# A change to a kernel

A Trainium2 kernel in raw Bass. Each change is traced through the code before it is run; then its result is given, and at the end why.

## The inputs

The reference program's inputs, by name, type and shape:

~~~text
L0_attn_x: float32 [4, 512, 512]
L0_attn_Wq: float32 [512, 2048]
L0_attn_Wk: float32 [512, 2048]
L0_attn_Wv: float32 [512, 2048]
L0_attn_Wproj: float32 [2048, 512]
L0_attn_q_rms_w: float32 [128]
L0_attn_k_rms_w: float32 [128]
L0_attn_subln_w: float32 [128]
L0_ffn_w_router: float32 [512, 8]
L0_ffn_w_fc: float32 [8, 512, 512]
L0_ffn_w_proj: float32 [8, 512, 512]
~~~

## The kernel

This version passes the check below. Parts that the changes do not touch are left out, as marked.

~~~python
from contextlib import ExitStack
import numpy as np
import concourse.bass as bass
from concourse import mybir
dt = mybir.dt
F32, F32R = dt.float32, dt.float32r
ALU = mybir.AluOpType
# ... lines 8 to 13 stand in the diff
NT = B * T // P
TB = T // P
CT = C // P
HG = 4
NHG = H // HG
GW = HG * D
# ... lines 20 to 22 left out
F = 512
# ... lines 24 to 35 left out
RAW = 8
W_ROUNDS = NHG * CT
YB = 4
def proj_block(s):
# ... lines 40 to 45 stand in the diff
    return ap.rearrange("o p c -> (o p) c")
def attention_phase(nc, sem, x_t, w_all, qk_w, consts, y_scratch, ident, w_raw, w_hi, w_lo, early_loaded, subln_d, subln, yn,
# ... lines 48 to 54 stand in the diff
            return ctx.enter_context(nc.sbuf_tensor(name, shape, dtype))
        slopes = sb("slopes", [P, HG])
# ... lines 57 to 70 left out
        ysq = sb("ysq", [P, HG, D + 1])
        kn = sb("kn", [P, GW])
        q_store = sb("q_store", [P, GW + P])
# ... lines 74 to 77 left out
        prob_t = sb("prob_t", [P, T])
# ... lines 79 to 81 left out
        k_r, q_r, y_r = small[:, 24:28], small[:, 28:32], small[:, 32:36]
# ... lines 83 to 86 left out
        k_ps, q_ps, v_ps = ps("k_ps"), ps("q_ps"), ps("v_ps")
        kt_ps, qt_ps = ps("kt_ps"), out_first
        score_ps, prob_ps, y_ps = ps("score_ps"), ps("prob_ps"), ps("y_ps")
        const_loaded = sem("const_loaded")
# ... lines 91 to 96 left out
        k_squared, q_squared, y_squared = sem("k_squared"), sem("q_squared"), sem("y_squared")
        k_summed, q_summed, y_summed = sem("k_summed"), sem("q_summed"), sem("y_summed")
        k_rstd, q_rstd, y_rstd = sem("k_rstd"), sem("q_rstd"), sem("y_rstd")
        k_normed, q_normed, y_normed = sem("k_normed"), sem("q_normed"), sem("y_normed")
        k_turned, q_turned = sem("k_turned"), sem("q_turned")
        k_rounded, q_rounded = sem("k_rounded"), sem("q_rounded")
        k_ready, q_ready, v_ready = sem("k_ready"), sem("q_ready"), sem("v_ready")
        scored, logits_ready, probs_ready = sem("scored"), sem("logits_ready"), sem("probs_ready")
        probs_turned, prob_t_ready = sem("probs_turned"), sem("prob_t_ready")
        y_done = sem("y_done")
        k_first_kept = sem("k_first_kept")
        y_stored = [sem("y_stored0"), sem("y_stored1")]
        set_up, scale_set, biases_set = sem("set_up"), sem("scale_set"), sem("biases_set")
# ... lines 110 to 113 left out
        its = NHG * B
        def w_block(group_parity, m, c):
            return group_parity * 3 * CT + m * CT + c
        def raw_block(it, m):
            return ((it + 1) % 2) * CT + m
# ... lines 119 to 125 stand in the diff
        def _(sp):
            for b in range(2):
                sp.nop(nofuse=True).then_inc(y_stored[b], 16)
            first = w_all[0:CT, :, :].rearrange("c p (m j) -> m p c j", m=3)
            sp.dma_start(x_raw[:, 0, :], x_t[0]).then_inc(x_loaded[0], 16)
            for m, at in FIRST[0:2]:
                if m == 1:
                    for c in range(CT):
                        sp.dma_start(w_raw[:, at + c, :], first[m][:, c, :]).then_inc(k_first[c], 16)
                else:
                    sp.dma_start(w_raw[:, at:at + CT, :], first[m]).then_inc(w_first[m], 16)
            sp.dma_start(ident[:, :], ident_d).then_inc(const_loaded, 16)
            sp.dma_start(qkw[:, :], qk_w).then_inc(const_loaded, 16)
            sp.dma_start(slopes[:, :], slopes_d).then_inc(const_loaded, 16)
            sp.wait_ge(w_ready, CT)
            sp.dma_start(w_raw[:, 0:CT, :], first[2]).then_inc(w_first[2], 16)
            sp.dma_start(x_raw[:, 1, :], x_t[1]).then_inc(x_loaded[1], 16)
            sp.dma_start(dist[:, :], dist_d).then_inc(dist_loaded, 16)
            sp.dma_start(subln[:, :], subln_d).then_inc(early_loaded, 16)
# ... lines 145 to 150 stand in the diff
                             rows_of(w_all[bass.ds(it + CT, 1), :, :])).then_inc(w_loaded, 16)
                for i in range(TB):
                    if last:
                        sp.wait_ge(w_ready, last_it * 3 + 3 * CT + i)
# ... lines 155 to 168 stand in the diff
                        .then_inc(x_cleared, 16)
                    sp.dma_start(y_slots[n] if last else rows_of(y_slots[bass.ds(n, 1), :, :]), zeros_d)\
# ... lines 171 to 173 left out
            left = SPARE_TILE + 1 - its * TB * X_CLEARED
            sp.dma_start(x_slots[:, its * TB * X_CLEARED:, :], zeros_d.unsqueeze(1).to_broadcast([P, left, C]))\
                .then_inc(x_cleared, 16)
# ... lines 177 to 192 stand in the diff
            def round_k(parity, i, count):
                act.wait_ge(k_turned, count)
                nc.scalar.activation(
                    kt_hi[:, bass.ds(parity, 1), :, i * P:(i + 1) * P].rearrange("p a h t -> p (a h) t"),
                    kt_ps[:, :].rearrange("p (h t) -> p h t", h=HG), ACT.Copy).then_inc(k_rounded, 1)
            def round_q(i, count):
                act.wait_ge(q_turned, count)
                out = qt_first if i == 0 else qt_hi[:, :, :]
                nc.scalar.activation(out, qt_ps[:, :].rearrange("p (h t) -> p h t", h=HG),
                                     ACT.Copy, scale=q_scale[:, 0:1]).then_inc(q_rounded, 1)
            def keep_v(parity, i, count):
                act.wait_ge(v_projected, count)
                nc.scalar.activation(one(vs[:, bass.ds(parity, 1), i, :]), v_ps[:, :], ACT.Copy)\
                    .then_inc(v_ready, 1)
            def round_first(m, at, first=0, last=CT):
                for c in range(first, last):
# ... lines 209 to 212 left out
                    nc.scalar.activation(w_hi[:, w_block(0, m, c), :], w_raw[:, at + c, :], ACT.Copy)\
# ... lines 214 to 220 stand in the diff
                    .then_inc(wp_rounded, 1)
            act.wait_ge(set_up, 1)
            for sq in (ksq, qsq):
                nc.scalar.activation(sq[:, :, D], half[:, :], ACT.Copy, scale=-2 * EPS).then_inc(set_up, 1)
# ... lines 225 to 235 left out
            round_q(0, 1)
# ... lines 237 to 243 stand in the diff
                    width = P * (i + 1)
                    nxt, nxt_i = (it % 2, i + 1) if i < TB - 1 else ((it + 1) % 2, 0)
                    ahead = not (last and i == TB - 1)
                    def softmax(h):
                        act.wait_ge(logits_ready, n * HG + h + 1)
                        nc.scalar.activation(prob[:, 0:width], logit[:, 0:width], ACT.Exp, scale=-1.0,
# ... lines 250 to 252 left out
                    def keep_prob_t(h):
                        act.wait_ge(probs_turned, n * HG + h + 1)
                        nc.scalar.activation(prob_t[:, 0:width], prob_ps[:, 0:width], ACT.Copy)\
                            .then_inc(prob_t_ready, 1)
                    softmax(0)
# ... lines 258 to 264 stand in the diff
                        round_y(1)
# ... lines 266 to 268 left out
                    if ahead:
                        square(qsq, q_ps, q_projected, n + 2, q_squared)
# ... lines 271 to 275 left out
                    if i < 3:
                        act.wait_ge(w_loaded, it * 16 + 16)
                        nc.scalar.activation(
                            one(w_hi[:, bass.ds(w_block((it // CT + 1) % 2, i, it % CT), 1), :]),
                            one(w_raw[:, bass.ds(raw_block(it, i), 1), :]), ACT.Copy).then_inc(w_rounded, 1)
# ... lines 281 to 298 left out
                        round_last(3)
# ... lines 300 to 306 stand in the diff
        @block.gpsimd
        def _(pool):
            def rstd(ms, r, summed, ready, count):
                pool.wait_ge(summed, count)
                nc.gpsimd.tensor_tensor(r, ms, half[:, :], ALU.pow).then_inc(ready, 1)
            def rstd_y(count):
# ... lines 313 to 322 left out
            pool.wait_ge(set_up, 5)
# ... lines 324 to 329 left out
        def _(dve):
            def heads(ap):
                return ap.rearrange("p (h d) -> p h d", h=HG)
            def row_means(sq, ms, squared, count, done):
                dve.wait_ge(squared, count)
                nc.vector.tensor_reduce(ms, sq[:, :, :], AX.X, ALU.add).then_inc(done, 1)
            def normalise(out, src, r, ready, count, done):
# ... lines 337 to 342 stand in the diff
                                        ALU.subtract).then_inc(x_ready, 1)
            def split_q(i, count):
                dve.wait_ge(q_rounded, count)
                if i == 0:
                    dve.nop(nofuse=True).then_inc(q_ready, 1)
# ... lines 348 to 351 left out
            def keep_first_k(count):
                dve.wait_ge(k_rounded, count)
                nc.vector.tensor_copy(kt_first[:, :, :].rearrange("p h t -> p (h t)"), kt_ps[:, :]).then_inc(k_first_kept, 1)
            def split_k(parity, i, count):
                dve.wait_ge(k_rounded, count)
# ... lines 357 to 391 left out
            def set_biases():
# ... lines 393 to 396 left out
                dve.nop(nofuse=True)
            def next_biases(hg):
                dve.wait_ge(logits_ready, (hg + 1) * B * TB * HG)
                for h in range(HG):
                    nc.vector.tensor_scalar(bias[:, h, :], bias[:, h, :], GROUP_SLOPE, None, ALU.mult)\
# ... lines 402 to 410 stand in the diff
                blk = proj_block((NHG - 1) * HG + h)
                nc.vector.tensor_tensor(w_lo[:, blk, :], w_raw[:, last_block[h], :], w_hi[:, blk, :],
                                        ALU.subtract).then_inc(wp_ready, 1)
            def body(hg, b, last):
                it = hg * B + b
                for i in range(TB):
# ... lines 417 to 420 left out
                    def logits(h):
                        dve.wait_ge(scored, n * HG + h + 1)
                        dve.nop(nofuse=True)
                        nc.vector.tensor_tensor_reduce(
                            out=logit[:, 0:width], in0=score_ps[:, 0:width],
                            in1=bias[:, h, T - width:T], scale=1.0, scalar=3e38,
                            op0=ALU.add, op1=ALU.min, accum_out=least[:, h:h + 1]).then_inc(logits_ready, 1)
# ... lines 428 to 444 stand in the diff
                    if ahead:
                        row_means(qsq, q_ms, q_squared, n + 2, q_summed)
                    logits(2)
                    if ahead:
                        normalise(qn[:, :], q_ps, q_r, q_rstd, n + 2, q_normed)
# ... lines 450 to 460 left out
                    if i < 3:
                        dve.wait_ge(w_rounded, it * 3 + 3 * CT + i + 1)
                        blk = w_block((hg + 1) % 2, i, b)
                        nc.vector.tensor_tensor(
                            one(w_lo[:, bass.ds(blk, 1), :]), one(w_raw[:, bass.ds(raw_block(it, i), 1), :]),
                            one(w_hi[:, bass.ds(blk, 1), :]), ALU.subtract).then_inc(w_ready, 1)
# ... lines 467 to 472 left out
                body(NHG - 1, b, False)
# ... lines 474 to 480 stand in the diff
                for s in range(first, last):
                    c, part = divmod(s, 3)
                    xs = (x_hi, x_hi, x_lo)[part][:, x_buf, c * P:(c + 1) * P]
                    ws = one((w_hi, w_lo, w_hi)[part][:, bass.ds(w_block(parity, m, c), 1), :])
                    mm = nc.tensor.matmul(out[:, :], xs, ws, start=(s == 0), stop=(s == 3 * CT - 1))
                return mm
            def turn(out, src, done):
                for h in range(HG):
                    mm = nc.tensor.transpose(out[:, h * P:(h + 1) * P], src[:, h * D:(h + 1) * D], ident[:, :])
                mm.then_inc(done, 1)
            def keep_busy(n):
                for _ in range(n):
                    nc.tensor.matmul(v_ps[:, 0:P], logit[:, 0:P], logit[:, 0:P], start=True, stop=True)
            def project_first(s, out, first=0, last=CT):
                for c in range(first, last):
                    pe.wait_ge(w_ready, s * CT + c + 1)
                    mm = project(out, FIRST[s][0], 0, 0, 3 * c, 3 * c + 3)
# ... lines 498 to 500 left out
            pe.wait_ge(set_up, 5)
# ... lines 502 to 504 left out
            project_first(0, k_ps, 1, 4).then_inc(k_projected, 1)
            keep_busy(6)
            project_first(1, q_ps).then_inc(q_projected, 1)
            pe.wait_ge(const_loaded, 48)
            pe.wait_ge(k_normed, 1)
            turn(kt_ps, kn, k_turned)
            project_first(2, v_ps, 0, 2)
# ... lines 512 to 522 stand in the diff
                    pe.wait_ge(wp_ready, HG)
                for h in range(HG):
                    for part in range(3):
                        ys = (yt_hi, yt_hi, yt_lo)[part][:, g, h * P:(h + 1) * P]
                        ws = (w_hi, w_lo, w_hi)[part][:, proj_block(g * HG + h), :]
                        mm = nc.tensor.matmul(out_first[:, :], ys, ws, start=(g == h == part == 0),
                                              stop=(g == NHG - 1 and h == HG - 1 and part == 2))
                return mm
            def body(it, last):
                for i in range(TB):
# ... lines 533 to 538 left out
                    def score(h):
# ... lines 540 to 543 left out
                        for part in range(3):
                            qs = (qt_hi, qt_hi, qt_lo)[part][:, h, :]
                            keys = one((kt_hi, kt_lo, kt_hi)[part][:, bass.ds(now, 1), h, 0:width])
                            mm = nc.tensor.matmul(score_ps[:, 0:width], qs, keys, start=(part == 0), stop=(part == 2))
                        mm.then_inc(scored, 1)
                    def turn_probs(h):
                        pe.wait_ge(probs_ready, n * HG + h + 1)
                        for j in range(i + 1):
                            mm = nc.tensor.transpose(prob_ps[:, j * P:(j + 1) * P], prob[:, j * P:(j + 1) * P],
                                                     ident[:, :])
                        mm.then_inc(probs_turned, 1)
                    def attend(h):
# ... lines 556 to 562 stand in the diff
                    if i == 0:
# ... lines 564 to 568 left out
                    if ahead:
                        pe.wait_ge(x_ready, n + 2)
# ... lines 571 to 581 stand in the diff
                        project(q_ps, 0, xb, wp).then_inc(q_projected, 1)
                    pe.wait_ge(v_ready, n + 1)
                    pe.wait_ge(y_normed, n + 1)
# ... lines 585 to 628 left out
def before_step(s, limit):
    return isinstance(s, int) and s < limit
def mixture_phase(nc, sem, y_scratch, subln, out_first, seam, wait_for_y, x_d, w_router, route_consts, w_experts,
                   x1_now, slot_now, x_cleared, zeros, slots_x, slots_g, slots_y, y_cleared, out_d, tables, shared):
    ident, w_raw, w_hi, w_lo, x1, slot, we_split, raw_loaded, dispatched, gates_sent = shared
    end_i, n_tiles, bases, owner, from_tile, tables_known = tables
    y_turned, yt_rounded, yt_ready, projected, wp_loaded, wp_rounded, wp_ready, y_loaded = seam
    ctx = ExitStack()
    with ctx:
        def sb(name, shape, dtype=F32):
            return ctx.enter_context(nc.sbuf_tensor(name, shape, dtype))
        w_r = sb("w_r", [P, CT, E])
        before = sb("before", [P, P])
        experts = sb("experts", [P, E])
        run = sb("run", [P, E])
        y_raw = sb("y_raw", [P, 2, NHG, GW])
        yt_hi = sb("yt_hi", [P, NHG, GW], F32R)
        yt_lo = sb("yt_lo", [P, NHG, GW], F32R)
# ... lines 647 to 651 left out
        rstd = sb("rstd", [P, 1])
# ... lines 653 to 658 stand in the diff
        floors = sb("floors", [P, E * NT])
# ... lines 660 to 697 left out
        turn_ps = [ps(f"turn_ps{g}") for g in range(NHG)]
        out_ps = [out_first, ps("out_ps1")]
        x1_ps, router_ps = ps("x1_ps"), ps("router_ps")
        rank_ps, total_ps = router_ps[:, E:2 * E], router_ps[:, 2 * E:3 * E]
        const_loaded, table_step = sem("p_const_loaded"), sem("table_step")
        x_loaded = [sem("xn_loaded0"), sem("xn_loaded1")]
        set_up = sem("p_set_up")
        summed, stats_done = sem("res_summed"), sem("stats_done")
# ... lines 706 to 711 stand in the diff
        next_ready, picked, slot_summed = sem("next_ready"), sem("picked"), sem("slot_summed")
        run_noted, head_step, head_known = sem("run_noted"), sem("head_step"), sem("head_known")
        turns_step = sem("turns_step")
# ... lines 715 to 721 stand in the diff
        def tile_of(tiles, t):
# ... lines 723 to 731 stand in the diff
            load_y(2, 0)
            load_x(1, 1)
            sp.dma_start(w_r[:, :, :], w_router.rearrange("(c p) e -> p c e", p=P)).then_inc(const_loaded, 16)
            for dst, src in zip((before, experts, run, floors, tiles), route_consts):
                sp.dma_start(dst[:, :], src).then_inc(const_loaded, 16)
            def step(s, b, h):
                if not before_step(s, 1) and not (isinstance(s, int) and s == NT - 2):
                    sp.wait_ge(y_turned, s * NHG + NHG)
# ... lines 740 to 742 left out
                if not before_step(s, 1):
                    sp.wait_ge(summed, s)
                    sp.nop(nofuse=True)
                    load_x(s + 1, 1 - b)
            sp.wait_ge(set_up, 5)
# ... lines 748 to 756 stand in the diff
                nc.scalar.activation(x1_t[:, :], x1_ps[:, :], ACT.Copy).then_inc(x1_t_ready, 1)
                out = x1[:, t, :] if isinstance(t, int) else one(x1[:, bass.ds(t, 1), :])
                nc.scalar.activation(out, x1_now[:, b, :], ACT.Copy).then_inc(x1_kept, 1)
            def second_weight(t, b):
                act.wait_ge(gap_ready, t + 1)
                act.wait_ge(gates_ready, t + 1)
                src = gap[:, t:t + 1] if isinstance(t, int) else gap[:, bass.ds(t, 1)]
# ... lines 764 to 770 stand in the diff
                        keep_x1(s - 1, 1 - b)
            token_steps(act, step)
            return second_weight, keep_x1
        def route_gpsimd(pool):
            def load_head(m, raw):
                if m == raw == 0:
                    pool.wait_ge(head_known, 2)
                    pool.wait_ge(y_turned, 2 * NHG)
                e = pool.value_load(turn_i[0:1, 0:1], min_val=0, max_val=E - 1)
                src = rows_of(w_experts[bass.ds(e, 1), :, m * CT * F:(m + 1) * CT * F])\
                    .rearrange("p (c f) -> p c f", c=CT)
                at = expert_block(0) + m * CT
                dst = w_raw[:, m * CT:(m + 1) * CT, :] if raw else w_hi[:, at:at + CT, :]
                pool.dma_start(dst, src).then_inc(we_loaded[m], 16)
            def load_second_raw():
                pool.wait_ge(we_split, CT + FT)
                e = pool.value_load(turn_i[0:1, 1:2], min_val=0, max_val=E - 1)
                src = rows_of(w_experts[bass.ds(e, 1), :, :])
# ... lines 789 to 811 left out
            def step(s, b, h):
# ... lines 813 to 822 left out
                if isinstance(s, int) and s == NT - 2:
                    load_second_raw()
            pool.wait_ge(set_up, 5)
            pool.wait_ge(g_cleared, 16)
            pool.wait_ge(x_cleared, 16 * (NHG * NT + 1))
# ... lines 828 to 836 stand in the diff
                dve.wait_ge(x_loaded[b], loaded)
# ... lines 838 to 841 left out
                dve.nop(nofuse=True)
                nc.vector.bn_aggr(mean_var[:, :], stats[:, :]).then_inc(var_ready, 1)
            def layernorm(t, b, sent):
# ... lines 845 to 850 left out
                nc.vector.tensor_scalar(x1_now[:, b, :], res[:, :], mean_var[:, 0:1], rstd[:, 0:1],
                                        ALU.subtract, ALU.mult).then_inc(x1_ready, 1)
            def choose(t):
# ... lines 854 to 871 left out
            def gates(t, b):
                dve.wait_ge(second_ready, t + 1)
                nc.vector.tensor_scalar(either[:, :], second[:, b:b + 1], 1.0, None, ALU.add).then_inc(either_ready, 1)
                dve.wait_ge(either_ready, t + 1)
                nc.vector.reciprocal(gate_now[:, b, 0:1], either[:, :]).then_inc(first_share, 1)
                dve.wait_ge(first_share, t + 1)
                nc.vector.tensor_tensor(gate_now[:, b, 1:2], second[:, b:b + 1], gate_now[:, b, 0:1], ALU.mult)\
                    .then_inc(gates_ready, 1)
# ... lines 880 to 935 left out
            def slot_tables(square_second, split_second):
# ... lines 937 to 964 left out
            dve.nop(nofuse=True).then_inc(gates_ready, 2)
            nc.vector.memset(half[:, :], -0.5).then_inc(set_up, 1)
            nc.vector.memset(eps[:, :], EPS).then_inc(set_up, 1)
            nc.vector.memset(ones[:, :], 1.0).then_inc(set_up, 1)
            nc.vector.memset(ones_b[:, :], 1.0).then_inc(set_up, 1)
            nc.vector.memset(zeros[:, :], 0.0).then_inc(set_up, 1)
            def step(s, b, h):
                if isinstance(s, int) and s == 1:
# ... lines 973 to 1007 stand in the diff
                        ys = (yt_hi, yt_hi, yt_lo)[part][:, g, h * P:(h + 1) * P]
                        ws = (w_hi, w_lo, w_hi)[part][:, proj_block(g * HG + h), :]
                        mm = nc.tensor.matmul(out_ps[b][:, :], ys, ws, start=(g == h == part == 0),
                                              stop=(g == NHG - 1 and h == HG - 1 and part == 2))
                return mm
            def keep_busy(out, n):
                for c in range(n):
                    nc.tensor.transpose(out[:, 0:P], ident[:, :], ident[:, :])
            def turn_x1(t, b):
                pe.wait_ge(x1_ready, t + 1)
                for c in range(CT):
                    mm = nc.tensor.transpose(x1_ps[:, c * P:(c + 1) * P], x1_now[:, b, c * P:(c + 1) * P], ident[:, :])
                mm.then_inc(x1_turned, 1)
            def route(t):
                pe.wait_ge(x1_t_ready, t + 1)
                for c in range(CT):
                    mm = nc.tensor.matmul(router_ps[:, 0:E], x1_t[:, c * P:(c + 1) * P], w_r[:, c, :],
                                          start=(c == 0), stop=(c == CT - 1))
                mm.then_inc(routed, 1)
            def rank(t):
                pe.wait_ge(both_ready, t + 1)
# ... lines 1029 to 1055 stand in the diff
        gs = sb("gs", [P, YB])
        beyond = sb("beyond", [P, 2 * NT, E - 1])
# ... lines 1058 to 1228 left out
        def slots_scalar(act, second_weight, keep_x1):
# ... lines 1230 to 1270 left out
            for t in range(NT):
# ... lines 1272 to 1278 stand in the diff
                op.then_inc(table_done, 1)
                dve.wait_ge(table_done, steps[0])
            nc.vector.memset(end_half[:, :], -0.5).then_inc(end_set_up, 1)
            def split_x(b, count):
                dve.wait_ge(xt_rounded, count)
                nc.vector.tensor_tensor(xt_lo[:, b, :], xt_ps[b][:, :], xt_hi[:, b, :], ALU.subtract)\
                    .then_inc(xt_ready, 1)
            def square(b, count):
                dve.wait_ge(relu_done, count)
                nc.vector.tensor_tensor(hid[:, b, :], relu[:, :], relu[:, :], ALU.mult).then_inc(hid_ready, 1)
# ... lines 1289 to 1311 left out
            def row_places():
# ... lines 1313 to 1317 left out
                for j in range(2):
# ... lines 1319 to 1321 left out
                    then(nc.vector.scalar_tensor_tensor(due_f[:, :, j], due_f[:, :, j], is_head[:, turn:turn + 1],
                                                        run_at[:, :, turn], ALU.mult, ALU.add))
                then(nc.vector.tensor_scalar(due_f[:, :, :], due_f[:, :, :], 1.0 / P, HALF_TILE, ALU.mult, ALU.add))
                then(nc.vector.tensor_scalar(due_f[:, :, :], due_f[:, :, :], WHOLE, None, ALU.add))
                for j in range(2):
                    then(nc.vector.tensor_scalar(due[:, j, :], due_f[:, :, j], WHOLE + (E - 2 + j) * REGION_TILES,
# ... lines 1328 to 1333 stand in the diff
            split_x(0, 1)
            split_x(1, 2)
            choose(NT - 2)
            add_residual(NT - 1, 1, 8 * NT)
            place(NT - 2, 0, 16 * NT - 32)
            layernorm(NT - 1, 1, 16 * NT - 32)
# ... lines 1340 to 1469 left out
        def _(dve):
            slots_vector(dve, *route_vector(dve))
        @block.tensor
# ... lines 1473 to 1479 stand in the diff
    ctx = ExitStack()
    with ctx:
        def sem(name):
            return ctx.enter_context(nc.semaphore(name))
        def sb(name, shape, dtype=F32):
            return ctx.enter_context(nc.sbuf_tensor(name, shape, dtype))
        w_raw = sb("w_raw", [P, RAW, GW])
        w_hi = sb("w_hi", [P, WB, GW], F32R)
        w_lo = sb("w_lo", [P, WB, GW], F32R)
        ident = sb("ident", [P, P])
        subln = sb("subln", [P, 1])
        x1_now = sb("x1_now", [P, 2, C])
        early_loaded = sem("early_loaded")
        x_cleared, y_cleared = sem("x_cleared"), sem("y_cleared")
        out_first = ctx.enter_context(nc.psum_tensor("out_first", [P, GW], F32))
        seam = (sem("y_turned"), sem("yt_rounded"), sem("yt_ready"), sem("projected"), sem("wp_loaded"),
# ... lines 1496 to 1513 left out
                      (a["before"], a["experts"], a["bases"], a["floors"], a["tiles"]), a["w_experts"],
                      x1_now, slot_now, x_cleared, zeros, slots_x, slots_g, slots_y, y_cleared, out_d, tables, shared)
def layout(inputs):
# ... lines 1517 to 1521 left out
    def rows(v):
# ... lines 1523 to 1556 left out
~~~

## The check

Each version is built for the chip and then run in the instruction-level simulator with its race detector on. The run must end, and the outputs must be finite and agree with the reference within bounds. A version can fail by a data race, a semaphore race, a deadlock, NaN or inf, wrong values, a read of memory that it has not written, or a refusal by the build. The simulator fills memory that was never written with NaN and refuses most reads of bytes that still belong to an earlier tile.

## Change 1, to the kernel above

~~~diff
--- before.py
+++ after.py
@@ -8,6 +8,8 @@
 ACT = mybir.ActivationFunctionType
 AX = mybir.AxisListType
 P = 128
+QB = 4
+QP = P // QB
 B, T, C = 4, 512, 512
 H, D = 16, 128
 EPS = 1e-5
@@ -40,6 +42,18 @@
     return (s % 3) * CT + s // 3 if s < 3 * CT else s
 def expert_block(e):
     return (CT + FT) * ((e + 2) % 3)
+def piece(n):
+    return (n + NT - 1) % NT * (QB * (NHG + 1)) + (n + NT - 1) // NT
+def block_columns(ap):
+    return ap.rearrange("p (b h i) -> p b h i", b=QB, h=HG)
+def turned_columns(ap):
+    return ap.rearrange("p (h a j) -> p a h j", h=HG, a=QB)
+def load_blocks(sp, dst, y_scratch, tile, done):
+    for b in range(QB):
+        at = tile * (QB * (NHG + 1)) + b * (NHG + 1) + 1
+        rows = y_scratch[at:at + NHG, :, :] if isinstance(tile, int) else y_scratch[bass.ds(at, NHG), :, :]
+        sp.dma_start(dst[b * QP:(b + 1) * QP, :, :].rearrange("p g (a c) -> p (g a) c", a=QB),
+                     rows.rearrange("g (a j) c -> j (g a) c", a=QB)).then_inc(done, 16)
 def one(ap):
     return ap.rearrange("p o c -> p (o c)")
 def rows_of(ap):
@@ -48,7 +62,6 @@
                     w_last, out_first, seam, zeros_d, slots_x, slots_y, x_cleared, y_cleared):
     ident_d, dist_d, slopes_d = consts
     y_turned, yt_rounded, yt_ready, projected, wp_loaded, wp_rounded, wp_ready, y_loaded = seam
-    y_of_tile = y_scratch[1:1 + NHG * NT, :, :].rearrange("(g t) p c -> t p g c", g=NHG)
     ctx = ExitStack()
     with ctx:
         def sb(name, shape, dtype=F32):
@@ -119,7 +132,7 @@
         FIRST = ((1, 0), (0, CT), (2, 0))
         last_it = its - 1
         LAST_STEP = its * TB - 1
-        turn_ps = (k_ps, q_ps, v_ps, kt_ps)
+        turned = (kn, q_store[:, 0:GW])
         yt_hi, yt_lo = kt_hi[:, 0, :, :], kt_lo[:, 0, :, :]
         last_block = (CT - 1, 0, 1, 2)
         @block.sync
@@ -145,6 +158,9 @@
             for n in (2, 3):
                 sp.wait_ge(x_ready, n - 1)
                 sp.dma_start(x_raw[:, n % 2, :], x_t[n]).then_inc(x_loaded[n % 2], 16)
+            def store_y(n, b):
+                sp.dma_start(y_scratch[bass.ds(piece(n), QB, NHG + 1), :, :].rearrange("b t c -> t b c"),
+                             yn[:, b, :].rearrange("p (b c) -> p b c", b=QB)).then_inc(y_stored[b], 16)
             def body(it, last):
                 sp.wait_ge(w_ready, it * 3 + 3 * (CT - 1) + 1)
                 sp.dma_start(w_raw[:, bass.ds(raw_block(it, 0), 3), :].rearrange("p m j -> p (m j)"),
@@ -155,14 +171,13 @@
                         sp.dma_start(w_raw[:, last_block[i], :], w_last[:, i, :]).then_inc(wp_loaded, 16)
                     if last and i == 1:
                         sp.wait_ge(y_stored[1], 16 * (((NHG - 1) * NT + 1) // 2 + 2))
-                        sp.dma_start(w_raw[:, CT:2 * CT, :], y_of_tile[0]).then_inc(early_loaded, 16)
+                        load_blocks(sp, w_raw[:, CT:2 * CT, :], y_scratch, 0, early_loaded)
                     if not last:
                         sp.wait_ge(x_ready, it * TB + i + 3)
                         sp.dma_start(x_raw[:, i % 2, :], rows_of(x_t[bass.ds((it * TB + i + 4) % NT, 1), :, :]))\
                             .then_inc(x_loaded[i % 2], 16)
                     sp.wait_ge(y_normed, it * TB + i + 1)
-                    sp.dma_start(rows_of(y_scratch[bass.ds(it * TB + i, 1), :, :]),
-                                 yn[:, i % 2, :]).then_inc(y_stored[i % 2], 16)
+                    store_y(it * TB + i, i % 2)
                     n = it * TB + i
                     tiles = slice(n * X_CLEARED, (n + 1) * X_CLEARED) if last else bass.ds(n * X_CLEARED, X_CLEARED)
                     sp.dma_start(x_slots[:, tiles, :], zeros_d.unsqueeze(1).to_broadcast([P, X_CLEARED, C]))\
@@ -177,16 +192,20 @@
             body(last_it, True)
             sp.wait_ge(y_stored[0], 16 * (((NHG - 1) * NT + 2) // 2 + 2))
             sp.wait_ge(y_turned, NHG)
-            sp.dma_start(w_raw[:, CT:2 * CT, :], y_of_tile[1]).then_inc(y_loaded[1], 16)
+            load_blocks(sp, w_raw[:, CT:2 * CT, :], y_scratch, 1, y_loaded[1])
             sp.wait_ge(y_normed, its * TB + 1)
-            sp.dma_start(y_scratch[its * TB, :, :], yn[:, 0, :]).then_inc(y_stored[0], 16)
+            store_y(its * TB, 0)
         @block.scalar
         def _(act):
             def square(out, src, projected, count, done):
-                if projected is not None:
-                    act.wait_ge(projected, count)
+                act.wait_ge(projected, count)
                 nc.scalar.activation(out[:, :, 0:D], src[:, :].rearrange("p (h d) -> p h d", h=HG), ACT.Square,
                                      scale=float(D) ** -0.5).then_inc(done, 1)
+            def square_y(count):
+                if count is not None:
+                    act.wait_ge(y_done, count)
+                nc.scalar.activation(ysq[:, :, 0:D].rearrange("p h (b i) -> p b h i", b=QB), block_columns(y_ps[:, :]),
+                                     ACT.Square, scale=float(D) ** -0.5).then_inc(y_squared, 1)
             def round_x(parity, loaded):
                 act.wait_ge(x_loaded[parity], loaded)
                 nc.scalar.activation(x_hi[:, parity, :], x_raw[:, parity, :], ACT.Copy).then_inc(x_rounded, 1)
@@ -214,7 +233,7 @@
                         .then_inc(w_rounded, 1)
             def round_y(g):
                 act.wait_ge(y_turned, g + 1)
-                nc.scalar.activation(yt_hi[:, g, :], turn_ps[g][:, :], ACT.Copy, scale=subln[:, 0:1])\
+                nc.scalar.activation(yt_hi[:, g, :], turned[g % 2][:, :], ACT.Copy, scale=subln[:, 0:1])\
                     .then_inc(yt_rounded, 1)
             def round_last(h):
                 nc.scalar.activation(w_hi[:, proj_block((NHG - 1) * HG + h), :], w_raw[:, last_block[h], :], ACT.Copy)\
@@ -237,7 +256,7 @@
             keep_v(0, 0, 1)
             act.wait_ge(set_up, 5)
             nc.scalar.activation(ysq[:, :, D], row_sum[:, 4:8], ACT.Square, scale=EPS ** 0.5)
-            square(ysq, y_ps, None, 0, y_squared)
+            square_y(None)
             def body(it, last):
                 for i in range(TB):
                     n = it * TB + i
@@ -258,7 +277,7 @@
                     if ahead:
                         square(ksq, k_ps, k_projected, n + 2, k_squared)
                     else:
-                        act.wait_ge(early_loaded, 32)
+                        act.wait_ge(early_loaded, 16 + 16 * QB)
                         round_y(0)
                     keep_prob_t(0)
                     if not ahead:
@@ -300,7 +319,7 @@
                     now_half = slice((i % 2) * HG, (i % 2 + 1) * HG)
                     act.wait_ge(probs_ready, n * HG + HG)
                     nc.scalar.activation(ysq[:, :, D], row_sum[:, now_half], ACT.Square, scale=EPS ** 0.5)
-                    square(ysq, y_ps, y_done, n + 1, y_squared)
+                    square_y(n + 1)
             with act.Fori(0, last_it) as it:
                 body(it, False)
             body(last_it, True)
@@ -337,6 +356,11 @@
                 dve.wait_ge(ready, count)
                 nc.vector.tensor_tensor(heads(out), heads(src[:, :]),
                                         r.unsqueeze(2).to_broadcast([P, HG, D]), ALU.mult).then_inc(done, 1)
+            def normalise_y(out, count):
+                dve.wait_ge(y_rstd, count)
+                nc.vector.tensor_tensor(block_columns(out), block_columns(y_ps[:, :]),
+                                        y_r.unsqueeze(1).unsqueeze(3).to_broadcast([P, QB, HG, QP]), ALU.mult)\
+                    .then_inc(y_normed, 1)
             def split_x(parity, count):
                 dve.wait_ge(x_rounded, count)
                 nc.vector.tensor_tensor(x_lo[:, parity, :], x_raw[:, parity, :], x_hi[:, parity, :],
@@ -402,9 +426,13 @@
                         .then_inc(biases_set, 1)
                 dve.wait_ge(biases_set, hg * HG + 2 * HG)
                 dve.nop(nofuse=True)
+            def turn_y(g):
+                if g >= 2:
+                    dve.wait_ge(yt_ready, g - 1)
+                nc.vector.transpose(turned_columns(turned[g % 2][:, :]), w_raw[:, CT + g, :]).then_inc(y_turned, 1)
             def split_y(g):
                 dve.wait_ge(yt_rounded, g + 1)
-                nc.vector.scalar_tensor_tensor(yt_lo[:, g, :], turn_ps[g][:, :], subln[:, 0:1],
+                nc.vector.scalar_tensor_tensor(yt_lo[:, g, :], turned[g % 2][:, :], subln[:, 0:1],
                                                yt_hi[:, g, :], ALU.mult, ALU.subtract).then_inc(yt_ready, 1)
             def split_last(h):
                 dve.wait_ge(wp_rounded, h + 1)
@@ -428,17 +456,21 @@
                     logits(0)
                     row_means(ysq, y_ms, y_squared, n + 1, y_summed)
                     dve.wait_ge(y_stored[i % 2], it * 32 + 16 * (i // 2 + 1))
-                    normalise(yn[:, i % 2, :], y_ps, y_r, y_rstd, n + 1, y_normed)
+                    normalise_y(yn[:, i % 2, :], n + 1)
                     if ahead:
                         row_means(ksq, k_ms, k_squared, n + 2, k_summed)
                     else:
-                        dve.wait_ge(early_loaded, 32)
-                        split_y(0)
+                        dve.wait_ge(early_loaded, 16 + 16 * QB)
+                        turn_y(0)
+                        turn_y(1)
                     logits(1)
                     if ahead:
                         normalise(kn[:, :], k_ps, k_r, k_rstd, n + 2, k_normed)
                     else:
+                        split_y(0)
+                        turn_y(2)
                         split_y(1)
+                        turn_y(3)
                         split_y(2)
                     if not (last and i >= 2):
                         split_x(i % 2, n + 3)
@@ -474,7 +506,7 @@
             body(NHG - 1, B - 1, True)
             row_means(ysq, y_ms, y_squared, its * TB + 1, y_summed)
             dve.wait_ge(y_stored[0], 16 * (its * TB // 2 + 1))
-            normalise(yn[:, 0, :], y_ps, y_r, y_rstd, its * TB + 1, y_normed)
+            normalise_y(yn[:, 0, :], its * TB + 1)
         @block.tensor
         def _(pe):
             def project(out, m, x_buf, parity, first=0, last=3 * CT):
@@ -512,11 +544,6 @@
             pe.wait_ge(q_normed, 1)
             turn(qt_ps, qn[:, :], q_turned)
             project_first(2, v_ps, 2, 4).then_inc(v_projected, 1)
-            def turn_y(g):
-                for h in range(HG):
-                    mm = nc.tensor.transpose(turn_ps[g][:, h * P:(h + 1) * P],
-                                             w_raw[:, CT + g, h * P:(h + 1) * P], ident[:, :])
-                mm.then_inc(y_turned, 1)
             def project_y(g):
                 pe.wait_ge(yt_ready, g + 1)
                 if g == NHG - 1:
@@ -556,7 +583,8 @@
                         pe.wait_ge(prob_t_ready, n * HG + h + 1)
                         for j in range(i + 1):
                             mm = nc.tensor.matmul(
-                                y_ps[:, h * D:(h + 1) * D], prob_t[:, j * P:(j + 1) * P],
+                                y_ps[:, :].rearrange("p (b h i) -> p h b i", b=QB, h=HG)[:, h, :, :],
+                                prob_t[:, j * P:(j + 1) * P],
                                 one(vs[:, bass.ds(now, 1), j, h * D:(h + 1) * D]),
                                 start=(j == 0), stop=(j == i))
                         return mm
@@ -571,11 +599,6 @@
                         if i == TB - 1:
                             pe.wait_ge(w_ready, it * 3 + (CT + 1) * 3)
                         project(k_ps, 1, xb, wp).then_inc(k_projected, 1)
-                    else:
-                        pe.wait_ge(early_loaded, 32)
-                        pe.wait_ge(v_ready, n + 1)
-                        for g in range(NHG):
-                            turn_y(g)
                     turn_probs(0)
                     score(1)
                     if ahead:
@@ -653,6 +676,7 @@
         half = sb("half2", [P, 1])
         eps = sb("eps2", [P, 1])
         x1_t = sb("x1_t", [P, C])
+        turned = sb("turned", [P, 2, GW])
         before_b = sb("before_b", [P, P], dt.bfloat16)
         ones_b = sb("ones_b", [P, P], dt.bfloat16)
         ones = sb("ones", [P, E])
@@ -706,6 +730,7 @@
         var_ready, var_biased, rstd_ready = sem("var_ready"), sem("var_biased"), sem("rstd_ready")
         x1_ready, x1_turned, x1_t_ready = sem("x1_ready"), sem("x1_turned"), sem("x1_t_ready")
         x1_kept = sem("x1_kept")
+        group_projected = sem("group_projected")
         routed, logits_kept, best_found = sem("routed"), sem("logits_kept"), sem("best_found")
         best_placed, chosen, taken_set = sem("best_placed"), sem("chosen"), sem("taken_set")
         both_ready, ranked, run_ready = sem("both_ready"), sem("ranked"), sem("run_ready")
@@ -715,7 +740,6 @@
         gap_ready, second_ready, either_ready = sem("gap_ready"), sem("second_ready"), sem("either_ready")
         first_share, gates_ready, g_cleared = sem("first_share"), sem("gates_ready"), sem("g_cleared")
         slots_ready, we_loaded = sem("slots_ready"), [sem("we0_loaded0"), sem("we0_loaded1")]
-        y_tiles = y_scratch[1:1 + NHG * NT, :, :].rearrange("(g t) p c -> t p g c", g=NHG)
         x_tiles = x_d.rearrange("(t p) c -> t p c", p=P)
         x_slots = slots_x.rearrange("(k p) c -> k p c", p=P)
         LAST = NHG - 1
@@ -723,9 +747,7 @@
             return tiles[t] if isinstance(t, int) else rows_of(tiles[bass.ds(t, 1), :, :])
         def route_sync(sp):
             def load_y(t, b):
-                src = y_tiles[t] if isinstance(t, int) else \
-                    y_tiles[bass.ds(t, 1), :, :, :].rearrange("o p g c -> (o p) g c")
-                sp.dma_start(y_raw[:, b, :, :], src).then_inc(y_loaded[b], 16)
+                load_blocks(sp, y_raw[:, b, :, :], y_scratch, t, y_loaded[b])
             def load_x(t, b):
                 sp.dma_start(x_nat[:, b, :], tile_of(x_tiles, t)).then_inc(x_loaded[b], 16)
             load_x(0, 0)
@@ -748,9 +770,13 @@
             sp.dma_start(slots_g.rearrange("(p k) o -> p (k o)", p=P), zeros[:, 0:SPARE_TILE + 1]).then_inc(g_cleared, 16)
             token_steps(sp, step)
         def route_scalar(act):
-            def round_y(g, count):
+            def round_y(g, count, s):
                 act.wait_ge(y_turned, count)
-                nc.scalar.activation(yt_hi[:, g, :], turn_ps[g][:, :], ACT.Copy, scale=subln[:, 0:1])\
+                if s is not None and g == NHG - 1:
+                    act.wait_ge(projected, s + 1)
+                elif s is not None:
+                    act.wait_ge(group_projected, (s - 1) * (NHG - 1) + g + 1)
+                nc.scalar.activation(yt_hi[:, g, :], turned[:, g % 2, :], ACT.Copy, scale=subln[:, 0:1])\
                     .then_inc(yt_rounded, 1)
             def keep_x1(t, b):
                 act.wait_ge(x1_turned, t + 1)
@@ -764,7 +790,7 @@
                 nc.scalar.activation(second[:, b:b + 1], src, ACT.Exp).then_inc(second_ready, 1)
             def step(s, b, h):
                 for g in range(NHG):
-                    round_y(g, s * NHG + NHG + g + 1)
+                    round_y(g, s * NHG + NHG + g + 1, None if before_step(s, 1) else s)
                     if g == 0 and not before_step(s, 2):
                         second_weight(s - 2, b)
                     if g == 1 and not before_step(s, 1):
@@ -828,9 +854,12 @@
             token_steps(pool, step)
             return step, inverse_std, dispatch, send_gates
         def route_vector(dve):
+            def turn_y(src, g, split):
+                dve.wait_ge(yt_ready, split)
+                nc.vector.transpose(turned_columns(turned[:, g % 2, :]), src[:, g, :]).then_inc(y_turned, 1)
             def split_y(g, count):
                 dve.wait_ge(yt_rounded, count)
-                nc.vector.scalar_tensor_tensor(yt_lo[:, g, :], turn_ps[g][:, :], subln[:, 0:1],
+                nc.vector.scalar_tensor_tensor(yt_lo[:, g, :], turned[:, g % 2, :], subln[:, 0:1],
                                                yt_hi[:, g, :], ALU.mult, ALU.subtract).then_inc(yt_ready, 1)
             def add_residual(t, b, loaded):
                 dve.wait_ge(projected, t + 1)
@@ -973,35 +1002,36 @@
                     dve.wait_ge(const_loaded, 96)
                     dve.nop(nofuse=True).then_inc(run_ready, 1)
                     nc.vector.tensor_copy(before_b[:, :], before[:, :]).then_inc(set_up, 1)
+                src = w_raw[:, CT:2 * CT, :] if before_step(s, 1) else y_raw[:, 1 - b, :, :]
                 if not before_step(s, 1):
                     add_residual(s - 1, 1 - b, 16 * h + 16 * b)
+                    split_y(3, s * NHG + NHG)
+                dve.wait_ge(y_loaded[1 - b], 16 * QB * h + 16 * QB)
+                turn_y(src, 0, s * NHG + NHG + 0 - 1)
                 if not before_step(s, 2):
                     place(s - 2, b, 32 * h - 32)
-                split_y(0, s * NHG + NHG + 1)
-                if not before_step(s, 2):
-                    gates(s - 2, b)
                 if not before_step(s, 1):
                     layernorm(s - 1, 1 - b, None if before_step(s, 3) else 32 * h - 32 + 32 * b)
                 if isinstance(s, int) and s == HEAD_STEP:
                     choose_head()
                 if isinstance(s, int) and s == HEAD_STEP + 1:
                     prepare_turns()
+                turn_y(src, 1, s * NHG + NHG)
+                split_y(0, s * NHG + NHG + 1)
+                if not before_step(s, 2):
+                    gates(s - 2, b)
+                turn_y(src, 2, s * NHG + NHG + 2 - 1)
                 split_y(1, s * NHG + NHG + 2)
+                turn_y(src, 3, s * NHG + NHG + 3 - 1)
                 split_y(2, s * NHG + NHG + 3)
                 if isinstance(s, int) and s in HEAD_SPLITS:
                     for c in HEAD_SPLITS[s][0::2]:
                         split_head(c)
                 if not before_step(s, 1):
                     choose(s - 1)
-                split_y(3, s * NHG + NHG + 4)
             token_steps(dve, step)
-            return add_residual, place, gates, layernorm, choose, slot_tables
+            return add_residual, place, gates, layernorm, choose, slot_tables, split_y
         def route_tensor(pe):
-            def turn_y(src, g):
-                for h in range(HG):
-                    mm = nc.tensor.transpose(turn_ps[g][:, h * P:(h + 1) * P],
-                                             src[:, h * P:(h + 1) * P], ident[:, :])
-                mm.then_inc(y_turned, 1)
             def project(b, g):
                 for h in range(HG):
                     for part in range(3):
@@ -1029,27 +1059,21 @@
                 nc.tensor.matmul(rank_ps, before_b[:, :], both[:, :], start=True, stop=True)
                 nc.tensor.matmul(total_ps, ones_b[:, :], both[:, :], start=True, stop=True).then_inc(ranked, 1)
             def step(s, b, h):
+                if before_step(s, 1):
+                    keep_busy(x1_ps, 20)
+                    return
                 for g in range(NHG):
                     pe.wait_ge(yt_ready, s * NHG + g + 1)
-                    if not before_step(s, 1):
-                        mm = project(b, g)
-                        if g == NHG - 1:
-                            mm.then_inc(projected, 1)
-                    if g == 0:
-                        pe.wait_ge(y_loaded[1 - b], 16 * h + 16)
-                    turn_y(w_raw[:, CT + g, :] if before_step(s, 1) else y_raw[:, 1 - b, g, :], g)
-                    if not before_step(s, 1):
-                        if g == 1:
-                            if before_step(s, 2):
-                                keep_busy(x1_ps, 12)
-                            turn_x1(s - 1, 1 - b)
-                        if g == 2:
-                            if before_step(s, 2):
-                                pe.wait_ge(const_loaded, 96)
-                                pe.wait_ge(set_up, 6)
-                            route(s - 1)
-                        if g == 3:
-                            rank(s - 1)
+                    project(b, g).then_inc(projected if g == NHG - 1 else group_projected, 1)
+                    if g == 1:
+                        turn_x1(s - 1, 1 - b)
+                    if g == 2:
+                        if before_step(s, 2):
+                            pe.wait_ge(const_loaded, 96)
+                            pe.wait_ge(set_up, 6)
+                        route(s - 1)
+                    if g == 3:
+                        rank(s - 1)
             token_steps(pe, step)
             return project, turn_x1, route, rank, keep_busy
         WT = CT + FT
@@ -1272,7 +1296,7 @@
                 act.wait_ge(mean_ready, t + 1)
                 nc.scalar.activation(x1[:, t, :], x1[:, t, :], ACT.Identity, scale=end_rstd[:, t:t + 1],
                                      bias=minus_mean[:, t:t + 1]).then_inc(fin_ready, 1)
-        def slots_vector(dve, add_residual, place, gates, layernorm, choose, slot_tables):
+        def slots_vector(dve, add_residual, place, gates, layernorm, choose, slot_tables, split_y):
             steps = [0]
             def then(op):
                 steps[0] += 1
@@ -1328,6 +1352,7 @@
                                                  end_tile[:, E - 3 + j:E - 2 + j], ALU.subtract, ALU.add))
                 dve.nop(nofuse=True).then_inc(slots_known, 1)
             add_residual(NT - 2, 0, 8 * NT)
+            split_y(3, NT * NHG)
             place(NT - 3, 1, 16 * NT - 64)
             gates(NT - 3, 1)
             layernorm(NT - 2, 0, 16 * NT - 32)
@@ -1473,7 +1498,7 @@
         def _(pe):
             slots_tensor(pe, *route_tensor(pe))
 def build(nc, a, out_d):
-    y_scratch = nc.dram_tensor("y_scratch", [NHG * NT + 1, P, GW], F32).ap()
+    y_scratch = nc.dram_tensor("y_scratch", [NT * QB * (NHG + 1), P, P], F32).ap()
     slots_x = nc.dram_tensor("slots_x", [(SPARE_TILE + 1) * P, C], F32).ap()
     slots_g = nc.dram_tensor("slots_g", [(SPARE_TILE + 1) * P, 1], F32).ap()
     slots_y = nc.dram_tensor("slots_y", [NHG * NT * P, C], F32).ap()
~~~

### Trace

1. Hunks in order.
- Constants QB=4, QP=32.
- Helpers `piece`, `block_columns`, `turned_columns`, `load_blocks`; `y_of_tile` goes.
- Attention `turn_ps` becomes `turned = (kn, q_store[:, 0:GW])`.
- SP: `store_y` and the `load_blocks` calls (`early_loaded`, `y_loaded[1]`).
- ACT: `square_y`; `round_y` reads `turned`; `early_loaded` 16+64=80.
- DVE: `normalise_y`, `turn_y`, interleaved splits.
- PE: `turn_y` removed with its `early_loaded` and `v_ready` waits; `attend` writes a strided `y_ps`.
- Mixture: new `turned` [P,2,GW], semaphore `group_projected`, four loads per tile, ACT waits, DVE order, PE step.
- Tail: `split_y(3, NT * NHG)`. `y_scratch` is now [320,128,128].

2. Do the pieces tile DRAM? NT=16. `piece(0)`=300, `piece(1)`=1, `piece(16)`=301, `piece(17)`=2, `piece(64)`=304. The four blocks lie 5 apart, so the last piece is 304+15=319, inside 320. Tile 0 is stored at n=1,17,33,49 in slots 1..4 of each block. The load takes `at = tile*20 + b*5 + 1` and four rows: 1..4, 6..9, 11..14, 16..19. The discarded n=0 output goes to slot 0, which is never loaded. The indices agree. How `bass.ds(304, 4, 5)` computes its end (320 or 324) is not printed.

3. Is the data permutation right? `attend` places head h, d=b*32+i at column b*128+h*32+i. Piece b therefore holds [t, h*32+i]. The load puts t=a*32+j on partition b*32+j, column a*128+h*32+i. Merging `(g a)` is legal: the g stride is 16384 and the a stride is 4096. A 32x32 Vector transpose swaps j and i, giving partition b*32+i at position (a,h,j). The output pattern walks `p a h j` over columns h*128+a*32+j, so partition d holds column h*128+t. That is exactly the old result of the PE transpose. The Trainium skill's VectorE page says this transpose works in 32x32 blocks only, and the code counts on that.

4. Operands. `square_y` has output strides 32, 129, 1 and a matching input shape [P,4,4,32]. `normalise_y` broadcasts y_r to [P,4,4,32], with three free dims. The matmul output is [P,4,32] for 128 moving columns, in one bank. Its start flag clears the bank's bits, but heads run one after another and each group is finished first. The transpose has output [P,4,4,32] against input [P,512]: the element counts agree, while the builder's shape rule is not shown.

5. Do the attention counts hold? Tile 0's last store is n=49. `y_stored[1]` starts at 16 and has 25 odd stores: 416, and the wait is 16*(24+2)=416. Store 51 follows `normalise_y`, which waits for 12*32+32=416, so it cannot fill that count early. For tile 1: 16+26*16=432, and the wait is 16*27=432. `early_loaded` is subln's 16 plus 64, with the full 80 awaited on both ACT and DVE. The second load into `w_raw[:, CT:2*CT]` waits for y_turned 4, by which time all DVE reads are complete.

6. Are `kn` and `q_store` free at the last step? DVE has passed `logits(0)`, which waits on `scored`; PE scored after it turned that step's k and q. The printed readers are done. Lines 74 to 77, which give q_store's aliases, are left out. turn_y(2) overwrites kn after yt_ready 1, and turn_y(3) overwrites q_store after yt_ready 2. Each split waits on `yt_rounded`, so ACT's read is covered and the same-engine read-after-write has a semaphore path. The sequence y_turned 1,2 / split0 / 3 / split1 / 4 / split2 has no cycle. The places of round_y(2), round_y(3) and split_y(3) are left out.

7. Mixture loads. At s=0, b=0, the wait is y_loaded[1] ≥ 64, met by the four w_raw loads. At s=1 it is y_loaded[0] ≥ 64, from load_y(2,0). At s=2, h=1, it is y_loaded[1] ≥ 128. Could the load for tile 3 mix increments with tile 1's? Printed SP code at s=1 to 13 waits for y_turned ≥ 4s+4; at s=1 that is 8, so tile 1 has been transposed. The load calls themselves are in omitted lines. GpSimd's first w_raw refill also waits for 8. `load_y(2, 0)` needs store 51: SP has waited for y_normed 62, and normalise 53 itself waited for that store.

8. Are `turned` and the yt buffers reused safely? At s=1, turn 0 waits for yt_ready 7 (g=2 of tile 1), turn 1 for 8, turn 2 for 9, turn 3 for 10. Each is the split that last read the slot. yt_hi is overwritten only after group_projected ≥ (s-1)*3+g+1: 1,2,3 at s=1 and 40,41,42 at s=14. g=3 waits for projected ≥ s+1, and tile 0 supplied the first. yt_lo follows through yt_rounded. At s=0 there is no earlier project from these buffers, so `None` is consistent.

9. Does the new order close a cycle? DVE step s: add_residual(s-1) needs projected s. For s=2 that is PE step 1, g=3, needing yt_ready 8, and split_y(3,8) was in DVE step 1. Then turn 0, place and layernorm run. PE projects g=0 and g=1, then turn_x1 needs layernorm, which comes before turn 1. ACT's round_y(0) has its turn and group 0, so second_weight releases gates. keep_x1 releases route, group 2 is projected before route, and round_y(3) needs the project that comes before rank. choose then releases rank. No printed cycle. At s=14 the splits reach 63, and the tail's 64 is matched.

10. Layernorm now precedes gates. If GpSimd waited for gates before computing rstd, that would deadlock. Its step, lines 813 to 822, is left out; var_ready is available earlier, at add_residual. The question stays open on an unseen line.

11. PSUM. out_ps[b] is rewritten after yt_ready 4s+1, whose split follows add_residual(s-2). x1_ps is rewritten after route waited on x1_t_ready. The router bank is rewritten only after x1_ready, behind place(s-2). The 20 busy transposes at s=0 write x1_ps before any use. The new `turned` costs 4 KiB per partition; the total cannot be formed. `yn` comes from outside, so its last store does not sit in the phase's freed space.

12. Weighing. No fault is certain. The riskiest new access is ACT overwriting yt_hi while PE may still project from it, closed by `act.wait_ge(group_projected, (s - 1) * (NHG - 1) + g + 1)` and, for g=3, `act.wait_ge(projected, s + 1)`. Remaining risks are the transpose's shapes, space, and GpSimd's unseen order. The forecast is a pass.

Verdict before the run: it passes the check (chance of passing: 77 in 100).

### Result

The version passed the check. It also gave the right result on a Trainium2 chip.

## Why change 1 passed

A near version failed with a data race:

~~~text
RaceCondition: Single-core race (core 0)
WRITE(kn) without proper synchronization with prior op READ(kn) which is DVE instruction #1168, but this WRITE is only synchronized with DVE instructions through #1164.
Prior Instruction I-1691 : DVE TensorScalarPtr wait:S[yt_rounded]>=1 out=[dt.float32r@kt_lo_set:[[4096, 128], [1, 512]]] in=[dt.float32@kn_set:[[512, 128], [1, 512]], dt.float32@subln_set:[[1, 128], [1, 1]], dt.float32r@kt_hi_set:[[4096, 128], [1, 512]]] op0=AluOpType.mult reverse0=False op1=AluOpType.subtract reverse1=False apply_transpose=False is_tensor_scalar_addr=False is_scalar_tensor_tensor=True is_tensor_tensor_scan=False negate_second_output=False  update:S[yt_ready]++1
[cut]
~~~

From that version to this one (the hunks that bear on the fault; 3 others are left out):

~~~diff
--- before.py
+++ after.py
@@ -428,4 +428,6 @@
                 dve.nop(nofuse=True)
             def turn_y(g):
+                if g >= 2:
+                    dve.wait_ge(yt_ready, g - 1)
                 nc.vector.transpose(turned_columns(turned[g % 2][:, :]), w_raw[:, CT + g, :]).then_inc(y_turned, 1)
             def split_y(g):
@@ -851,5 +855,6 @@
             return step, inverse_std, dispatch, send_gates
         def route_vector(dve):
-            def turn_y(src, g):
+            def turn_y(src, g, split):
+                dve.wait_ge(yt_ready, split)
                 nc.vector.transpose(turned_columns(turned[:, g % 2, :]), src[:, g, :]).then_inc(y_turned, 1)
             def split_y(g, count):
@@ -1003,5 +1008,5 @@
                     split_y(3, s * NHG + NHG)
                 dve.wait_ge(y_loaded[1 - b], 16 * QB * h + 16 * QB)
-                turn_y(src, 0)
+                turn_y(src, 0, s * NHG + NHG + 0 - 1)
                 if not before_step(s, 2):
                     place(s - 2, b, 32 * h - 32)
@@ -1012,11 +1017,11 @@
                 if isinstance(s, int) and s == HEAD_STEP + 1:
                     prepare_turns()
-                turn_y(src, 1)
+                turn_y(src, 1, s * NHG + NHG)
                 split_y(0, s * NHG + NHG + 1)
                 if not before_step(s, 2):
                     gates(s - 2, b)
-                turn_y(src, 2)
+                turn_y(src, 2, s * NHG + NHG + 2 - 1)
                 split_y(1, s * NHG + NHG + 2)
-                turn_y(src, 3)
+                turn_y(src, 3, s * NHG + NHG + 3 - 1)
                 split_y(2, s * NHG + NHG + 3)
                 if isinstance(s, int) and s in HEAD_SPLITS:
~~~

The easiest break is slot reuse. Four groups pass through two buffers, `turned = (kn, q_store[:, 0:GW])`, so `turn_y(2)` overwrites `kn`, which `split_y(0)` reads, on the same Vector queue.

In this version `turn_y` holds `if g >= 2: dve.wait_ge(yt_ready, g - 1)`. Group 2 waits for 1 and group 3 for 2, each the split that last read the slot. That split itself waits on `yt_rounded`, so the Scalar read is covered too.

The near version lacks that wait. Its message names READ(kn) by the DVE TensorScalarPtr I-1691, waiting `S[yt_rounded]>=1` and incrementing `yt_ready`: this is `split_y(0)`. The message is cut before it prints the writer; in the printed order of the last step, the next Vector write to `kn` after `split_y(0)` is `turn_y(2)`.

The deciding rule comes from the message: in a slot reuse like this one, a Vector write after a Vector read of the same bytes must be ordered by a wait or an explicit drain, not by queue order. The VectorE page measures only read-after-write as stale, so harm on a chip from the near version is not shown.

The mixture `turn_y` gained the same protection: at s=1 its waits are 7, 8, 9 and 10, the splits that last read each slot. Without them that part was not run to a message.

The trace in hindsight. The forecast was right. Steps 6 and 8 decided it: "turn_y(2) overwrites kn after yt_ready 1" is the very pair that the near version leaves open, and the mixture waits of 7 to 10 recount correctly. The store counts 416 and 432, the last piece 319, and the `group_projected` waits 1 to 3 and 40 to 42 also recount. 

The result settles the doubts about the `bass.ds(304, 4, 5)` end, the transpose shapes, space, and GpSimd's order around `inverse_std`. Step 10 rested on left-out lines, as did parts of steps 6 and 7. Step 12 named `yt_hi` as the riskiest access; the near message shows that `kn` reuse mattered at least as much, and step 6 had closed it.

To carry over. When per-group PSUM banks are replaced by two alternating SBUF buffers written and read on the Vector queue, check that each overwrite waits on the semaphore of the last read of that slot, same-engine reads included.
